# A change to a kernel

A Trainium2 kernel in Tile for eight cores. Each change is traced through the code before it is run; then its result is given, and at the end why.

## The inputs

From the reference program:

~~~python
kernel_name = 'mk_vit_tower_cls_d1_tok_img2048_r4_5ffa75'
~~~

The reference program's inputs, by name, type and shape, before any split over the cores:

~~~text
x: bfloat16 [8, 256, 64, 2]
cls_tok: bfloat16 [1, 1, 512]
L0_tok_log_dt: bfloat16 [256]
L0_tok_B_ri: bfloat16 [256, 64, 2]
L0_tok_inv_A_real: bfloat16 [256, 64]
L0_tok_A_imag: bfloat16 [256, 64]
L0_attn_c_attn_w: bfloat16 [576, 512]
L0_attn_c_attn_b: bfloat16 [576]
L0_attn_c_proj_w: bfloat16 [512, 512]
L0_attn_c_proj_b: bfloat16 [512]
L0_ffn_router_w: bfloat16 [32, 512]
L0_ffn_expert_bias: bfloat16 [32]
L0_ffn_gate_w: bfloat16 [32, 256, 512]
L0_ffn_up_w: bfloat16 [32, 256, 512]
L0_ffn_down_w: bfloat16 [32, 512, 256]
L0_ffn_shared_gate_w: bfloat16 [256, 512]
L0_ffn_shared_up_w: bfloat16 [256, 512]
L0_ffn_shared_down_w: bfloat16 [512, 256]
~~~

## The kernel

This version passes the check below. Parts that the changes do not touch are left out, as marked.

~~~python
import concourse.bass as bass
import concourse.tile as tile
from concourse import mybir
from concourse.libnrt import PhysicalAddress, get_dma_mask_from_physical, logical_to_physical_core_id
from concourse.masks import make_identity
F32 = mybir.dt.float32
BF = mybir.dt.bfloat16
F16 = mybir.dt.float16
I32 = mybir.dt.int32
U32 = mybir.dt.uint32
AF = mybir.ActivationFunctionType
OP = mybir.AluOpType
AX = mybir.AxisListType
GROUPS = [list(range(8))]
ALL = ("core_a", "core_b", "hbm")
MASKV = -30000.0
def input_shard_spec():
    return {
        "x": (None, ALL, None, None),
        "L0_tok_log_dt": (ALL,),
        "L0_tok_B_ri": (ALL, None, None),
        "L0_tok_inv_A_real": (ALL, None),
        "L0_tok_A_imag": (ALL, None),
        "L0_ffn_gate_w": (ALL, None, None),
        "L0_ffn_up_w": (ALL, None, None),
        "L0_ffn_down_w": (ALL, None, None),
    }
def bc(ap, axis, n):
    a = ap.unsqueeze(axis)
    shape = list(a.shape)
    shape[axis] = n
    return a.to_broadcast(shape)
class K:
    pass
class InOrder:
    def __init__(self, tc, eng, last=None):
        self.tc, self.eng, self.last = tc, eng, last
    def __getattr__(self, name):
        def call(*a, **kw):
            i = getattr(self.eng, name)(*a, **kw)
            if self.last is not None:
                self.tc.add_manual_dep(i.ins, self.last.ins.name, mybir.DependencyInfo(
                    mybir.DependencyClass.NoSync, mybir.DependencyReason.DATA), reason="issue order")
            self.last = i
            return i
        return call
def setup(k):
    nc, cp = k.nc, k.cp
    k.ident = cp.tile([128, 128], BF, name="ident")
    make_identity(nc, k.ident[:])
    k.ones = cp.tile([128, 128], BF, name="ones")
    nc.vector.memset(k.ones[:], 1.0)
    k.oned = cp.tile([128, 128], BF, name="oned")
    nc.vector.memset(k.oned[:], 1.0 / 512)
    k.zero = cp.tile([128, 512], BF, name="zero")
    nc.gpsimd.memset(k.zero[:], 0.0)
def masks(k):
    nc, cp = k.nc, k.cp
    G = k.gq
    k.mask_t = cp.tile([128, 128], BF, name="mask_t")
# ... lines 61 to 63 left out
    k.mask_q = cp.tile([128, 128], BF, name="mask_q")
# ... lines 65 to 67 left out
    k.mq2 = cp.tile([128, 256], BF, name="mq2")
# ... lines 69 to 71 left out
    k.mt2 = cp.tile([128, 256], BF, name="mt2")
# ... lines 73 to 75 left out
    k.row5 = cp.tile([14, 128], BF, name="row5")
# ... lines 77 to 79 left out
def selectors(k):
    nc, cp = k.nc, k.cp
    G = k.gq
    k.sel = cp.tile([128, 4, 128], BF, name="sel")
# ... lines 84 to 87 left out
    k.jm = cp.tile([128, 4], BF, name="jm")
# ... lines 89 to 93 left out
def transposes(k, pieces, evac, tag="pst", after=None):
    nc = k.nc
    ps = k.pst.tile([128, 1024], BF, name=tag)
    for i, (src, rows, cols) in enumerate(pieces):
        t = nc.tensor.transpose(ps[0:cols, i * 128:i * 128 + rows], src, k.ident[0:rows, 0:rows])
        if after is not None:
            k.tc.add_manual_dep(t.ins, after.ins.name, mybir.DependencyInfo(
                mybir.DependencyClass.NoSync, mybir.DependencyReason.DATA), reason="issue order")
    evac(ps)
def load_weights(k):
    nc, cp, ins = k.nc, k.cp, k.ins
    w = ins["L0_attn_c_attn_w"]
    k.wq_n = k.stg.tile([128, 4, 512], BF, name="wq_n")
    nc.sync.dma_start(out=k.wq_n[:], in_=w[0:512, :].rearrange("(a p) d -> p a d", p=128))
    k.wkv_n = k.stg.tile([64, 512], BF, name="wkv_n")
    nc.sync.dma_start(out=k.wkv_n[:], in_=w[512:576, :])
    k.wp_n = k.stg.tile([128, 4, 512], BF, name="wp_n")
    nc.sync.dma_start(out=k.wp_n[:], in_=ins["L0_attn_c_proj_w"].rearrange("(a p) d -> p a d", p=128))
    k.rw_n = k.stg.tile([32, 512], BF, name="rw_n")
    nc.sync.dma_start(out=k.rw_n[:], in_=ins["L0_ffn_router_w"][:, :])
    b = ins["L0_attn_c_attn_b"]
    k.bias_n = k.stg.tile([20, 128], BF, name="bias_n")
# ... lines 116 to 120 left out
    k.ebias = cp.tile([128, 32], BF, name="ebias")
    nc.sync.dma_start(out=k.ebias[:], in_=ins["L0_ffn_expert_bias"][:].partition_broadcast(128))
    k.g_n, k.u_n, k.d_n = [], [], []
    for e in range(5):
        g = k.stg.tile([128, 2, 512], BF, name=f"g_n{e}")
        u = k.stg.tile([128, 2, 512], BF, name=f"u_n{e}")
        d = k.stg.tile([128, 4, 256], BF, name=f"d_n{e}")
# ... lines 128 to 136 left out
def prep_attn_weights(k):
    nc, cp = k.nc, k.cp
    ident = k.ident
    k.bT = cp.tile([128, 20], F32, name="bT")
    def ev(ps):
        nc.scalar.copy(out=k.bT[:, 0:14], in_=ps[:, 0:14])
    transposes(k, [(k.bias_n[0:14, :], 14, 128)], ev)
    k.wqT = cp.tile([128, 4, 512], BF, name="wqT")
    k.wpT = cp.tile([128, 4, 512], BF, name="wpT")
    for dst, src in ((k.wqT, k.wq_n), (k.wpT, k.wp_n)):
        for kp in range(2):
            def ev(ps, dst=dst, kp=kp):
                nc.scalar.copy(out=dst[:, 2 * kp:2 * kp + 2, :].rearrange("p a m -> p (a m)"), in_=ps[:])
            transposes(k, [(src[:, a, (2 * kp + kk) * 128:(2 * kp + kk + 1) * 128], 128, 128)
                           for kk in range(2) for a in range(4)], ev, ("pst", "pse")[kp])
    k.wk4 = cp.tile([128, 4, 4, 32], BF, name="wk4")
    k.wv4 = cp.tile([128, 4, 4, 32], BF, name="wv4")
    def ev(ps):
        v = ps[:, 0:512].rearrange("p (a m) -> p a m", a=4)
        nc.scalar.copy(out=k.wk4[:], in_=bc(v[:, :, 0:32], 2, 4))
        nc.scalar.copy(out=k.wv4[:], in_=bc(v[:, :, 32:64], 2, 4))
    transposes(k, [(k.wkv_n[:, a * 128:(a + 1) * 128], 64, 128) for a in range(4)], ev)
    k.rwT = cp.tile([128, 4, 33], BF, name="rwT")
    def ev(ps):
        nc.scalar.copy(out=k.rwT[:, :, 0:32], in_=ps[:, 0:512].rearrange("p (a m) -> p a m", a=4)[:, :, 0:32])
    transposes(k, [(k.rw_n[:, a * 128:(a + 1) * 128], 32, 128) for a in range(4)], ev)
    nc.gpsimd.memset(k.rwT[:, :, 32:33], 1.0 / 512)
    k.rws = cp.tile([128, 32], F32, name="rws")
    ps = k.psm.tile([128, 512], F32, name="mm")
    for kt in range(4):
        nc.tensor.matmul(ps[:, 0:32], lhsT=k.ones[:], rhs=k.rwT[:, kt, 0:32], start=(kt == 0), stop=(kt == 3))
    nc.scalar.copy(out=k.rws[:], in_=ps[:, 0:32])
def prep_expert(k, e, after=None, evac_after=None, parts="gud"):
    nc, cp = k.nc, k.cp
    if e == 0:
        k.gTa = cp.tile([128, 4, 4, 256], BF, name="gTa")
        k.uTa = cp.tile([128, 4, 4, 256], BF, name="uTa")
        k.dTa = cp.tile([128, 4, 2, 512], BF, name="dTa")
    if e < 4:
        gT, uT, dT = k.gTa[:, e], k.uTa[:, e], k.dTa[:, e]
    elif "g" in parts:
        gT = cp.tile([128, 4, 256], BF, name="gTs")[:]
        uT = cp.tile([128, 4, 256], BF, name="uTs")[:]
        dT = cp.tile([128, 2, 512], BF, name="dTs")[:]
    else:
        gT, uT, dT = k.ew[e]
    for part, tag, dst, src in (("g", "pst", gT, k.g_n[e]), ("u", "pse", uT, k.u_n[e])):
        def ev(ps, dst=dst):
            nc.scalar.copy(out=dst.rearrange("p a m -> p (a m)"), in_=ps[:])
# ... lines 186 to 188 left out
    def ev(ps):
        c = nc.scalar.copy(out=dT.rearrange("p a m -> p (a m)"), in_=ps[:])
        if evac_after is not None:
            k.tc.add_manual_dep(c.ins, evac_after.ins.name, mybir.DependencyInfo(
                mybir.DependencyClass.NoSync, mybir.DependencyReason.DATA), reason="issue order")
# ... lines 194 to 197 left out
def s4_loads(k):
    nc, ins, sp = k.nc, k.ins, k.s4p
    x = ins["x"]
    xn = sp.tile([128, 2, 128], BF, name="xn")
    pn = sp.tile([128, 128], BF, name="pn")
    nc.vector.memset(pn[:], 0.0)
    dtt = sp.tile([128, 16], BF, name="dtt")
# ... lines 205 to 218 left out
def s4(k):
    nc, ins = k.nc, k.ins
    sp = k.s4p
    tc = k.tc
    V, G, A = nc.vector, nc.gpsimd, nc.scalar
    xn, pn, dtt = k.xn, k.pn, k.dtt
    pp = k.pst.tile([128, 1024], BF, name="pst")
# ... lines 226 to 231 left out
    par = sp.tile([128, 3, 64], F32, name="par")
    V.tensor_copy(out=par[:], in_=pp[:, 0:384].rearrange("p (a m) -> p a m", a=3)[:, :, 0:64])
    px = k.pst.tile([128, 1024], BF, name="pse")
# ... lines 235 to 239 left out
    C = sp.tile([128, 2, 128], F32, name="C")
    V.tensor_copy(out=C[:].rearrange("p r (cc m) -> p (r cc) m", cc=2),
                  in_=px[:, 0:512].rearrange("p (a m) -> p a m", a=4)[:, :, 0:64])
    invA, Aim, Br, Bi = par[:, 0, 0:16], par[:, 0, 16:32], par[:, 1, 32:48], par[:, 2, 32:48]
    t = sp.tile([128, 24, 16], F32, name="t")
    T = lambda i: t[:, i, :]
    dt, ea, u, v, D, rD, one_u, u2, v2, zr, zi = [T(i) for i in range(11)]
    A.activation(out=dt, in_=dtt[:], func=AF.Exp)
    A.activation(out=ea, in_=invA, func=AF.Exp)
    V.scalar_tensor_tensor(out=u, in0=dt, scalar=0.5, in1=ea, op0=OP.mult, op1=OP.mult)
    V.scalar_tensor_tensor(out=v, in0=dt, scalar=0.5, in1=Aim, op0=OP.mult, op1=OP.mult)
    V.tensor_scalar(out=one_u, in0=u, scalar1=1.0, scalar2=None, op0=OP.add)
    V.tensor_mul(out=v2, in0=v, in1=v)
    V.tensor_mul(out=u2, in0=one_u, in1=one_u)
    V.tensor_add(out=D, in0=u2, in1=v2)
    V.reciprocal(out=rD, in_=D)
    a0, a1, a2, a3, a4, a5, a6, a7 = [T(i) for i in range(11, 19)]
    V.tensor_scalar(out=a0, in0=u, scalar1=-1.0, scalar2=1.0, op0=OP.mult, op1=OP.add)
    V.tensor_mul(out=a0, in0=a0, in1=one_u)
    V.tensor_sub(out=a0, in0=a0, in1=v2)
    Q = sp.tile([128, 2, 65, 16], F32, name="Q")
    V.memset(Q[:, 0, 0, :], 1.0)
    V.memset(Q[:, 1, 0, :], 0.0)
    V.tensor_mul(out=Q[:, 0, 1, :], in0=a0, in1=rD)
    V.scalar_tensor_tensor(out=Q[:, 1, 1, :], in0=v, scalar=2.0, in1=rD, op0=OP.mult, op1=OP.mult)
    sc = a1
    V.scalar_tensor_tensor(out=sc, in0=dt, scalar=2.0, in1=rD, op0=OP.mult, op1=OP.mult)
# ... lines 267 to 274 left out
    Ct = sp.tile([128, 2, 8, 16], F32, name="Ct")
    tmp = sp.tile([128, 4, 8, 16], F32, name="ctmp")
# ... lines 277 to 285 left out
    q1 = sp.tile([128, 4, 32, 16], F32, name="q1")
    def cmul(or_, oi_, ar, ai, br, bi, t4, im=None):
        im = im or V
        im.tensor_mul(out=t4[2], in0=ar, in1=bi)
        im.tensor_mul(out=t4[3], in0=ai, in1=br)
        V.tensor_mul(out=t4[0], in0=ar, in1=br)
        V.tensor_mul(out=t4[1], in0=ai, in1=bi)
        V.tensor_sub(out=or_, in0=t4[0], in1=t4[1])
        V.tensor_add(out=oi_, in0=t4[2], in1=t4[3])
    def level(lv, im=None):
        m = 1 << lv
        cmul(Q[:, 0, m + 1:2 * m + 1], Q[:, 1, m + 1:2 * m + 1], Q[:, 0, 1:m + 1], Q[:, 1, 1:m + 1],
             bc(Q[:, 0, m, :], 1, m), bc(Q[:, 1, m, :], 1, m), [q1[:, i, 0:m] for i in range(4)], im)
    for lv in range(5):
        level(lv)
    V = InOrder(tc, V)
    G = InOrder(tc, G)
    P = sp.tile([128, 2, 8, 16], F32, name="P")
    pq = sp.tile([128, 4, 4, 16], F32, name="pq")
# ... lines 305 to 311 left out
    W = sp.tile([128, 2, 8, 8, 16], F32, name="W")
    wt = sp.tile([128, 2, 8, 8, 16], F32, name="wt")
# ... lines 314 to 319 left out
    V.tensor_mul(out=W[:, 0], in0=cr, in1=pr)
    V.tensor_mul(out=q1[:, 0], in0=Qa[0], in1=Qa[2])
    V.tensor_mul(out=q1[:, 1], in0=Qa[1], in1=Qa[3])
    V.tensor_sub(out=Q[:, 0, 33:65], in0=q1[:, 0], in1=q1[:, 1])
    V.tensor_sub(out=W[:, 0], in0=W[:, 0], in1=wt[:, 0])
    G.tensor_mul(out=wt[:, 1], in0=ci, in1=pr)
    V.tensor_add(out=Q[:, 1, 33:65], in0=q1[:, 2], in1=q1[:, 3])
    V.tensor_mul(out=W[:, 1], in0=cr, in1=pi)
    V.scalar_tensor_tensor(out=W[:, 1], in0=W[:, 1], scalar=-1.0, in1=wt[:, 1], op0=OP.mult, op1=OP.subtract)
# ... lines 329 to 331 left out
    pk = [k.psa.tile([128, 8, 8, 8], F32, name=f"acc{i}") for i in range(2)]
# ... lines 333 to 338 left out
    send = [sp.tile([128, 8, 4, 16], F32, name=f"send{a2}") for a2 in range(2)]
    recv = [sp.tile([128, 8, 4, 16], F32, name=f"recv{hh}") for hh in range(2)]
# ... lines 341 to 355 left out
    hT = k.ap.tile([128, 4, 257], F32, name="hT")
    hb = k.ap.tile([128, 4, 257], BF, name="hb")
    sq = k.ap.tile([128, 4, 257], BF, name="sq")
    V = nc.vector
    cls = k.bT[:, 10:14].unsqueeze(2)
    V.tensor_copy(out=hT[:, :, 0:1], in_=cls)
    V.tensor_copy(out=hb[:, :, 0:1], in_=cls)
    A.activation(out=sq[:, :, 0:1], in_=cls, func=AF.Square)
    def place(t, hh):
        return t[:, :, 1:257].rearrange("p k (r x h) -> p k r x h", r=8, x=2)[:, :, :, hh, :]
    for hh in range(2):
        rv = recv[hh][:].rearrange("p r k h -> p k r h")
        V.tensor_copy(out=place(hb, hh), in_=rv)
# ... lines 369 to 374 left out
def layernorm(k, hT, out, pool, hb, sq, warm=0):
    nc = k.nc
    V, A, G, T = InOrder(k.tc, nc.vector), nc.scalar, k.gq, nc.tensor
    s1 = k.psa.tile([128, 512], F32, name="acc0")
    s2 = k.psa.tile([128, 512], F32, name="acc1")
    for kt in range(4):
        T.matmul(s1[:, 0:257], lhsT=k.oned[:], rhs=hb[:, kt, :], start=(kt == 0), stop=(kt == 3))
    for kt in range(4):
        last = T.matmul(s2[:, 0:257], lhsT=k.oned[:], rhs=sq[:, kt, :], start=(kt == 0), stop=(kt == 3))
    if warm:
        W = InOrder(k.tc, T, last)
        wm = k.psm.tile([128, 512], F32, name="mm")
        for _ in range(warm):
            W.matmul(wm[:], lhsT=k.ident[:], rhs=k.zero[:], start=True, stop=True)
    m = pool.tile([128, 257], F32, name="ln_m")
    V.tensor_copy(out=m[:], in_=s1[:, 0:257])
    d = pool.tile([128, 4, 257], F32, name="ln_d")
    G.tensor_sub(out=d[:, 2:4], in0=hT[:, 2:4], in1=bc(m[:], 1, 2))
    m2 = pool.tile([128, 257], F32, name="ln_m2")
    V.tensor_mul(out=m2[:], in0=m[:], in1=m[:])
    var = pool.tile([128, 257], F32, name="ln_var")
    V.tensor_sub(out=var[:], in0=s2[:, 0:257], in1=m2[:])
    V.tensor_scalar(out=var[:], in0=var[:], scalar1=0.0, scalar2=1e-5, op0=OP.max, op1=OP.add)
    A.activation(out=var[:], in_=var[:], func=AF.Ln)
    rstd = pool.tile([128, 257], F32, name="ln_rstd")
    A.activation(out=rstd[:], in_=var[:], func=AF.Exp, scale=-0.5)
    V.tensor_sub(out=d[:, 0:2], in0=hT[:, 0:2], in1=bc(m[:], 1, 2))
    for i in (0, 2):
        V.tensor_mul(out=out[:, i:i + 2], in0=d[:, i:i + 2], in1=bc(rstd[:], 1, 2))
    return W.last if warm else last
def attention(k, hT, hb, sq, rT, rb, rl, rq):
    nc = k.nc
    ap = k.ap
    V, G, A, T = nc.vector, nc.gpsimd, nc.scalar, nc.tensor
    SC = 32 ** -0.5
    hn = ap.tile([128, 4, 257], BF, name="hn")
# ... lines 411 to 414 left out
    qT = ap.tile([128, 4, 257], BF, name="qT")
    k4 = ap.tile([128, 257], BF, name="k4")
    v4 = ap.tile([128, 3, 128], BF, name="v4")
    ps = k.psm.tile([128, 512], F32, name="mm")
    for kt in range(4):
        T.matmul(ps[:, 0:257], lhsT=k.wk4[:, kt].rearrange("p a f -> p (a f)"), rhs=hn[:, kt, :], start=(kt == 0), stop=(kt == 3))
    A.activation(out=k4[:], in_=ps[:, 0:257], func=AF.Identity, bias=k.bT[:, 4:5])
    for m in range(4):
        ps = k.psm.tile([128, 512], F32, name="mm")
        for kt in range(4):
# ... lines 425 to 429 left out
    for i, (p0, n) in enumerate(((0, 128), (128, 128), (256, 1))):
        ps = k.psm.tile([128, 512], F32, name="mm")
        for kt in range(4):
# ... lines 433 to 435 left out
        V.tensor_copy(out=v4[0:n, i, :], in_=ps[0:n, 0:128])
    qC = ap.tile([128, 4, 4], BF, name="qC")
    V.tensor_mul(out=qC[:], in0=bc(qT[:, :, 256], 2, 4), in1=bc(k.jm[:], 1, 4))
    mx = ap.tile([128, 2, 4, 32], BF, name="mx")
    G.memset(mx[:], 0.0)
    RT = [slice(32 * j, 32 * j + 32) for j in range(4)]
    def bank(shape, mask):
        ps = k.psm.tile(shape, F32, name="mm")
        T.matmul(ps[:], lhsT=k.ident[:], rhs=bc(mask, 1, shape[1]), start=True, stop=False)
        return ps
    for jj in ((0, 1), (2, 3)):
        ps = {j: bank([128, 4, 128], k.mask_q[:]) for j in jj}
        for kt in range(4):
# ... lines 449 to 463 left out
    k.ew.append(prep_expert(k, 4, mid, parts="gu"))
    nmT = ap.tile([128, 2, 128], BF, name="nmT")
    pt = k.psm.tile([128, 1024], BF, name="mm")
    for qt in range(2):
        mid = T.transpose(pt[:, qt * 128:(qt + 1) * 128], mx[:, qt].rearrange("p a b -> p (a b)"), k.ident[:])
    V.tensor_scalar(out=nmT[:], in0=pt[:, 0:256].rearrange("p (a b) -> p a b", a=2), scalar1=-1.0, scalar2=None, op0=OP.mult)
    prep_expert(k, 4, mid, parts="d")
    E0 = [ap.tile([128, 4, 256], BF, name=f"E0_{j}") for j in range(4)]
    E1 = [ap.tile([128, 4, 128], BF, name=f"E1_{j}") for j in range(4)]
    nmf = nmT[:].rearrange("p a b -> p (a b)")
    ctxT = ap.tile([128, 4, 257], BF, name="ctxT")
    def scores0(kp):
        for jj in ((0, 1), (2, 3)):
            ps = {j: bank([128, 2, 256], k.mt2[:]) for j in jj}
            for kk in range(2):
                kt = 2 * kp + kk
                for j in jj:
                    T.matmul(ps[j][:, kk, :], lhsT=k4[RT[j], 0:128], rhs=qT[RT[j], kt, 0:256], start=False, stop=False)
                for j in jj:
                    T.matmul(ps[j][:, kk, :], lhsT=k.sel[RT[j], kt, :], rhs=nmf[RT[j]], start=False, stop=(kk == 1))
            for j in jj:
                A.activation(out=E0[j][:, 2 * kp:2 * kp + 2, :], in_=ps[j][:], func=AF.Exp, scale=SC)
    def scores1():
        for jj in ((0, 1), (2, 3)):
            ps = {j: bank([128, 4, 128], k.mask_t[:]) for j in jj}
            for kt in range(4):
                for j in jj:
                    T.matmul(ps[j][:, kt, :], lhsT=k4[RT[j], 128:256], rhs=qT[RT[j], kt, 128:256], start=False, stop=False)
                for j in jj:
                    T.matmul(ps[j][:, kt, :], lhsT=k.sel[RT[j], kt, :], rhs=nmT[RT[j], 1, :], start=False, stop=(kt == 3))
            for j in jj:
                A.activation(out=E1[j][:], in_=ps[j][:], func=AF.Exp, scale=SC)
    def context(kp):
        pc, pd = [k.psm.tile([128, 2, 256], F32, name="mm") if kp else k.psa.tile([128, 2, 256], F32, name=f"acc{i}")
                  for i in range(2)]
        for dst, w0, w1 in ((pd, k.ones[:, 0:32], k.ones[:, 0:32]), (pc, v4[:, 0, 0:32], v4[:, 1, 0:32])):
            for j, s in enumerate(RT):
                T.matmul(dst[s], lhsT=w0, rhs=E0[j][:, 2 * kp:2 * kp + 2, :], start=True, stop=False)
            for j, s in enumerate(RT):
                T.matmul(dst[s, :, 128:256], lhsT=w1, rhs=E1[j][:, 2 * kp:2 * kp + 2, :], start=False, stop=True)
        ld = ap.tile([128, 2, 256], F32, name=f"ld{kp}")
        A.activation(out=ld[:], in_=pd[:], func=AF.Ln)
        A.activation(out=ld[:], in_=ld[:], func=AF.Exp, scale=-1.0)
        V.tensor_mul(out=ctxT[:, 2 * kp:2 * kp + 2, 0:256], in0=pc[:], in1=ld[:])
# ... lines 508 to 510 left out
    psC = k.psm.tile([128, 512], F32, name="mm")
    T.matmul(psC[0:16, 0:257], lhsT=qC[:].rearrange("p a b -> p (a b)"), rhs=k4[:], start=True, stop=True)
    mxC = ap.tile([16, 4], F32, name="mxC")
    V.reduce_max(out=mxC[:, 0:1], in_=psC[0:16, 0:257], axis=AX.X)
    V.tensor_scalar(out=mxC[:, 1:2], in0=mxC[:, 0:1], scalar1=-SC, scalar2=None, op0=OP.mult)
    eC = ap.tile([16, 257], F32, name="eC")
    A.activation(out=eC[:], in_=psC[0:16, 0:257], func=AF.Exp, bias=mxC[:, 1:2], scale=SC, accum_out=mxC[:, 2:3])
    V.reciprocal(out=mxC[:, 3:4], in_=mxC[:, 2:3])
    pC = ap.tile([16, 257], BF, name="pC")
    V.tensor_scalar(out=pC[:], in0=eC[:], scalar1=mxC[:, 3:4], scalar2=None, op0=OP.mult)
    pCT = ap.tile([128, 3, 16], BF, name="pCT")
    pt = k.psm.tile([128, 1024], BF, name="mm")
    for i, (p0, n) in enumerate(((0, 128), (128, 128), (256, 1))):
        T.transpose(pt[0:n, i * 16:(i + 1) * 16], pC[:, p0:p0 + n], k.ident[0:16, 0:16])
    V.tensor_copy(out=pCT[:, 0:2], in_=pt[:, 0:32].rearrange("p (a b) -> p a b", a=2))
    V.tensor_copy(out=pCT[0:1, 2], in_=pt[0:1, 32:48])
    context(0)
    context(1)
    psC = k.psm.tile([128, 512], F32, name="mm")
    for i, n in enumerate((128, 128, 1)):
        T.matmul(psC[:, 0:16], lhsT=v4[0:n, i, :], rhs=pCT[0:n, i, :], start=(i == 0), stop=(i == 2))
    cC = ap.tile([128, 4, 4], F32, name="cC")
    V.tensor_mul(out=cC[:], in0=psC[:, 0:16].rearrange("p (a b) -> p a b", a=4), in1=bc(k.jm[:], 1, 4))
    with nc.allow_low_precision("one head of four is not zero"):
        V.reduce_sum(out=ctxT[:, :, 256], in_=cC[:], axis=AX.X)
    for m in range(4):
        ps = k.psm.tile([128, 512], F32, name="mm")
        for kt in range(4):
            T.matmul(ps[:, 0:257], lhsT=k.wpT[:, kt, m * 128:(m + 1) * 128], rhs=ctxT[:, kt, :], start=(kt == 0), stop=(kt == 3))
        V.scalar_tensor_tensor(out=rT[:, m, :], in0=ps[:, 0:257], scalar=k.bT[:, 6 + m:7 + m], in1=hT[:, m, :],
                               op0=OP.add, op1=OP.add)
# ... lines 542 to 547 left out
def router(k, pool, rT, rb, rl, rq, hn2):
    nc = k.nc
    ap = k.ap
    T, G = nc.tensor, nc.gpsimd
    V, A = InOrder(k.tc, nc.vector), InOrder(k.tc, nc.scalar)
    lr = ap.tile([128, 3, 34], F32, name="lr")
    G.memset(lr[:, 2, :], 0.0)
    sm = ap.tile([128, 3], F32, name="sm")
    G.memset(sm[:], 1.0)
    ps_ = pool.tile([128, 8, 3, 4], F32, name="p_send")
    k.prl = pool.tile([128, 8, 12], F32, name="prl")
    G.memset(ps_[:], 0.0)
    s1 = k.psa.tile([128, 512], F32, name="acc0")
    s2 = k.psa.tile([128, 512], F32, name="acc1")
# ... lines 562 to 565 left out
    ps = k.psm.tile([128, 512], F32, name="mm")
    pv = ps[:, 0:102].rearrange("p (a b) -> p a b", a=3)
    for i, (p0, n) in enumerate(((1, 128), (129, 128), (0, 1))):
        for src in (rb, rl):
            for kt in range(4):
                T.matmul(pv[0:n, i, 0:33], lhsT=src[:, kt, p0:p0 + n], rhs=k.rwT[:, kt, :],
                         start=(src is rb and kt == 0), stop=(src is rl and kt == 3))
        for kt in range(4):
            T.matmul(pv[0:n, i, 33:34], lhsT=rq[:, kt, p0:p0 + n], rhs=k.oned[:, 0:1], start=(kt == 0), stop=(kt == 3))
    m = ap.tile([128, 257], F32, name="ln_m")
    A.copy(out=m[:], in_=s1[:, 0:257])
    m2 = ap.tile([128, 257], F32, name="ln_m2")
    A.activation(out=m2[:], in_=s1[:, 0:257], func=AF.Square)
    d = ap.tile([128, 4, 257], F32, name="ln_d")
    G.tensor_sub(out=d[:, 2:4], in0=rT[:, 2:4], in1=bc(m[:], 1, 2))
    V.tensor_copy(out=lr[:, 0:2], in_=pv[:, 0:2])
    V.tensor_copy(out=lr[0:1, 2], in_=pv[0:1, 2])
    st = ap.tile([128, 3], F32, name="st")
    V.tensor_mul(out=st[:], in0=lr[:, :, 32], in1=lr[:, :, 32])
    V.tensor_sub(out=st[:], in0=lr[:, :, 33], in1=st[:])
    V.tensor_scalar(out=st[:], in0=st[:], scalar1=0.0, scalar2=1e-5, op0=OP.max, op1=OP.add)
    A.activation(out=st[:], in_=st[:], func=AF.Ln)
    A.activation(out=st[:], in_=st[:], func=AF.Exp, scale=-0.5)
    var = ap.tile([128, 257], F32, name="ln_var")
    V.tensor_sub(out=var[:], in0=s2[:, 0:257], in1=m2[:])
    lg = ap.tile([128, 3, 32], F32, name="lg")
# ... lines 592 to 595 left out
    ab = ap.tile([128, 3, 32], F32, name="ab")
    A.activation(out=ab[:], in_=lg[:], func=AF.Abs)
    A.activation(out=ab[:], in_=ab[:], func=AF.Exp, scale=-1.0)
    A.activation(out=ab[:], in_=ab[:], func=AF.Ln, bias=1.0)
    A.activation(out=var[:], in_=var[:], func=AF.Ln)
    V.tensor_sub(out=d[:, 0:2], in0=rT[:, 0:2], in1=bc(m[:], 1, 2))
    V.scalar_tensor_tensor(out=ab[:], in0=lg[:], scalar=0.0, in1=ab[:], op0=OP.max, op1=OP.add)
    V.tensor_scalar(out=ab[:], in0=ab[:], scalar1=1e-36, scalar2=None, op0=OP.max)
    sc = ap.tile([128, 3, 32], F32, name="sc")
    A.activation(out=sc[:], in_=ab[:], func=AF.Ln)
    A.activation(out=sc[:], in_=sc[:], func=AF.Exp, scale=0.5)
    rstd = ap.tile([128, 257], F32, name="ln_rstd")
    A.activation(out=rstd[:], in_=var[:], func=AF.Exp, scale=-0.5)
    G.tensor_mul(out=hn2[:, 2:4], in0=d[:, 2:4], in1=bc(rstd[:], 1, 2))
    bi = ap.tile([128, 3, 32], F32, name="bi")
    V.tensor_add(out=bi[:], in0=sc[:], in1=bc(k.ebias[:], 1, 3))
    m8 = ap.tile([128, 3, 8], F32, name="m8")
    p = ap.tile([128, 3, 32], F32, name="p")
# ... lines 614 to 623 left out
    V.tensor_mul(out=hn2[:, 0:2], in0=d[:, 0:2], in1=bc(rstd[:], 1, 2))
    return ps_
def ffn_act(k, pool, gT, uT, rhs_of, n, tag, T):
    nc = k.nc
    V, A = nc.vector, nc.scalar
    act = pool.tile([128, 2, 512], BF, name=f"act{tag}")
    for it in range(2):
        pg = k.psm.tile([128, 512], F32, name="mm")
        pu = k.psm.tile([128, 512], F32, name="mm")
        for dst, w in ((pg, gT), (pu, uT)):
            for kt in range(4):
                T.matmul(dst[:, 0:n], lhsT=w(kt, it), rhs=rhs_of(kt), start=(kt == 0), stop=(kt == 3))
        g = pool.tile([128, 512], BF, name=f"gc{tag}")
        u = pool.tile([128, 512], BF, name=f"uc{tag}")
        V.tensor_scalar(out=g[:, 0:n], in0=pg[:, 0:n], scalar1=7.0, scalar2=-7.0, op0=OP.min, op1=OP.max)
        A.activation(out=g[:, 0:n], in_=g[:, 0:n], func=AF.Silu)
        V.tensor_scalar(out=u[:, 0:n], in0=pu[:, 0:n], scalar1=7.0, scalar2=-7.0, op0=OP.min, op1=OP.max)
        V.tensor_mul(out=act[:, it, 0:n], in0=g[:, 0:n], in1=u[:, 0:n])
    return act
def shared_gates(k, pool, hn2):
    nc = k.nc
    T = InOrder(k.tc, nc.tensor, k.counts)
    gT, uT, _ = k.ew[4]
    out = []
    for it in range(2):
        for x, w in enumerate((gT, uT)):
            ps = k.psm.tile([128, 512], F32, name="mm") if it else k.psa.tile([128, 512], F32, name=f"acc{x}")
            for kt in range(4):
                T.matmul(ps[:, 0:257], lhsT=w[:, kt, it * 128:(it + 1) * 128], rhs=hn2[:, kt, :], start=(kt == 0), stop=(kt == 3))
            g = pool.tile([128, 257], BF, name=f"sg{it}{x}")
            nc.scalar.copy(out=g[:], in_=ps[:, 0:257])
            out.append(g)
    wm = k.psa.tile([128, 512], F32, name="acc0")
    for _ in range(4):
        T.matmul(wm[:], lhsT=k.ident[:], rhs=k.zero[:], start=True, stop=True)
    return out
def shared_act(k, act, gates):
    nc, V = k.nc, k.vo
    for g in gates:
        V.tensor_scalar(out=g[:], in0=g[:], scalar1=7.0, scalar2=-7.0, op0=OP.min, op1=OP.max)
    for it in range(2):
        nc.scalar.activation(out=gates[2 * it][:], in_=gates[2 * it][:], func=AF.Silu)
NJ = 17
NA = 18
CH = 3
NV = 20
TRASH = 2056
PROWS = 35 * 128
def moe_setup(k):
    nc, cp = k.nc, k.cp
    G = k.gq
    k.xall = nc.dram_tensor("xall", [2056, 512], BF)
    k.part = nc.dram_tensor("part", [PROWS, 512], BF)
    k.tri = cp.tile([128, 128], BF, name="tri")
# ... lines 678 to 680 left out
    k.rst = cp.tile([128, 4, NJ], F32, name="rst")
    G.memset(k.rst[:], 1.0)
    G.memset(k.rst[:, :, 0:1], 0.0)
    def iota(name, shape, dt, pattern, base=0, cm=0):
        t = cp.tile(shape, dt, name=name)
        G.iota(t[:], pattern=pattern, base=base, channel_multiplier=cm, allow_small_or_imprecise_dtypes=True)
        return t
    k.iob = iota("iob", [128, 128, NJ], F16, [[1, 128], [0, NJ]])
    k.ioa = iota("ioa", [128, NA, NJ], F16, [[1, NA], [0, NJ]])
    k.ids = iota("ids", [128, NJ], F16, [[128, NJ]], cm=1)
    k.trash = iota("trash", [128, NA], F32, [[128, NA]], base=TRASH, cm=1)
    k.ones32 = cp.tile([128, 4], F32, name="ones32")
    G.memset(k.ones32[:], 1.0)
    k.lim = iota("lim", [128, 4, 5], F32, [[0, 4], [128 * CH, 5]], base=128 * CH)
    k.iov = iota("iov", [128, NV, 3], F32, [[1, NV], [0, 3]])
    w = NV * CH + NA
    k.vidx = cp.tile([128, w], U32, name="vidx")
    G.memset(k.vidx[:], 0)
    k.vpw = cp.tile([128, w], F32, name="vpw")
    G.memset(k.vpw[:], 0.0)
    k.vsct = iota("vsct", [128, 5, NA], U32, [[0, 5], [128, NA]], base=TRASH, cm=1)
def build_index(k, mp, prl):
    nc = k.nc
    V, A, G, T = nc.vector, nc.scalar, nc.gpsimd, nc.tensor
    p4 = mp.tile([128, 4, NJ], F32, name="p4")
# ... lines 706 to 710 left out
    mk = mp.tile([128, 4, NJ], BF, name="mk")
    V.tensor_scalar(out=mk[:], in0=p4[:], scalar1=0.0, scalar2=None, op0=OP.is_gt)
    pi = k.psm.tile([128, 512], F32, name="mm")
    mkf = mk[:].rearrange("p e j -> p (e j)")
    T.matmul(pi[:, 0:68], lhsT=k.tri[:], rhs=mkf, start=True, stop=True)
    pt = k.psm.tile([128, 512], F32, name="mm")
    k.counts = T.matmul(pt[:, 0:68], lhsT=k.ones[:], rhs=mkf, start=True, stop=True)
    inc = mp.tile([128, 4, NJ], F32, name="inc")
    V.tensor_tensor_scan(out=inc[:].rearrange("p e j -> p (e j)"), data0=k.rst[:].rearrange("p e j -> p (e j)"),
                         data1=pt[:, 0:68], initial=0.0, op0=OP.mult, op1=OP.add)
    pos = mp.tile([128, 4, NJ], F32, name="pos")
# ... lines 722 to 724 left out
    off = mp.tile([128, 4, NJ], F32, name="off")
    V.tensor_scalar(out=off[:], in0=mk[:], scalar1=-4096.0, scalar2=4096.0, op0=OP.mult, op1=OP.add)
    V.tensor_add(out=pos[:], in0=pos[:], in1=off[:])
    posi = mp.tile([128, 4, NJ], I32, name="posi")
    V.tensor_copy(out=posi[:], in_=pos[:])
    bi = mp.tile([128, 4, NJ], I32, name="posbi")
    V.tensor_scalar(out=bi[:], in0=posi[:], scalar1=127, scalar2=None, op0=OP.bitwise_and)
    ai = mp.tile([128, 4, NJ], I32, name="posai")
    V.tensor_scalar(out=ai[:], in0=posi[:], scalar1=7, scalar2=None, op0=OP.arith_shift_right)
    pb = mp.tile([128, 4, NJ], F16, name="posb")
    V.tensor_copy(out=pb[:], in_=bi[:])
    pa = mp.tile([128, 4, NJ], F16, name="posa")
    V.tensor_copy(out=pa[:], in_=ai[:])
    p16 = mp.tile([128, 4, NJ], F16, name="p16")
    V.tensor_copy(out=p16[:], in_=p4[:])
    k.inc, k.vo = inc, V
    k.idx, k.sct, k.pw = [], [], []
    k.pa, k.pb, k.p16 = pa, pb, p16
def chunk_layout(k, mp):
    nc = k.nc
    V, inc = k.vo, k.inc
    ge = mp.tile([128, 4, 5], F32, name="ge")
    V.tensor_tensor(out=ge[:], in0=bc(inc[:, :, 16], 2, 5), in1=k.lim[:], op=OP.is_gt)
    ov = mp.tile([128, 4], F32, name="ov")
    V.reduce_sum(out=ov[:], in_=ge[:], axis=AX.X)
    cum = mp.tile([128, 4], F32, name="cum")
    V.tensor_tensor_scan(out=cum[:], data0=k.ones32[:], data1=ov[:], initial=0.0, op0=OP.mult, op1=OP.add)
    gv = mp.tile([128, NV, 3], F32, name="gv")
    V.tensor_tensor(out=gv[:], in0=k.iov[:], in1=bc(cum[:, 0:3], 1, NV), op=OP.is_ge)
    ev = mp.tile([128, NV], F32, name="ev")
    V.reduce_sum(out=ev[:], in_=gv[:], axis=AX.X)
    k.evi = mp.tile([128, NV], I32, name="evi")
    V.tensor_copy(out=k.evi[:], in_=ev[:])
    k.cumi = mp.tile([128, 4], I32, name="cumi")
    V.tensor_copy(out=k.cumi[:], in_=cum[:])
def expert_index(k, mp, e, between=None, after=None, T=None):
    nc = k.nc
    V, A = nc.vector, nc.scalar
    T = T or nc.tensor
    pa, pb, p16 = k.pa, k.pb, k.p16
    Vn, V = V, k.vo
    ob = mp.tile([128, 128, NJ], F16, name=f"ob{e}")
    V.tensor_tensor(out=ob[:], in0=bc(pb[:, e], 1, 128), in1=k.iob[:], op=OP.is_equal)
    if between is not None:
        between()
    ra = mp.tile([128, 2, NA, NJ], F16, name=f"ra{e}")
    eq = mp.tile([128, NA, NJ], F16, name=f"eq{e}")
    V.tensor_tensor(out=eq[:], in0=bc(pa[:, e], 1, NA), in1=k.ioa[:], op=OP.is_equal)
    V.tensor_mul(out=ra[:, 0], in0=eq[:], in1=bc(k.ids[:], 1, NA))
    V.tensor_mul(out=ra[:, 1], in0=eq[:], in1=bc(p16[:, e], 1, NA))
    if e == 0:
        chunk_layout(k, mp)
    if after is not None:
        after()
    V = Vn
    ps = k.psm.tile([128, 512], F32, name="mm")
    for j in range(NJ):
        k.index_mm = T.matmul(ps[:, 0:2 * NA], lhsT=ob[:, :, j], rhs=ra[:, :, :, j].rearrange("p q a -> p (q a)"),
                 start=(j == 0), stop=(j == NJ - 1))
    pw = mp.tile([128, NA], F32, name=f"pw{e}")
    A.copy(out=pw[:], in_=ps[:, NA:2 * NA])
    idx = mp.tile([128, NA], U32, name=f"idx{e}")
    A.copy(out=idx[:], in_=ps[:, 0:NA])
    sf = mp.tile([128, NA], F32, name=f"sf{e}")
    V.scalar_tensor_tensor(out=sf[:], in0=pw[:], scalar=0.0, in1=k.trash[:], op0=OP.is_le, op1=OP.mult)
    sct = mp.tile([128, NA], U32, name=f"sct{e}")
    V.tensor_add(out=sct[:], in0=sf[:], in1=ps[:, 0:NA])
    start = 0 if e == 0 else nc.values_load(k.cumi[0:1, e - 1:e], engines=(mybir.EngineType.DVE,), min_val=0, max_val=15)
    vs = k.vsct[:].rearrange("p a b -> p (a b)")
    for dst, src_ in ((k.vidx[:], idx), (vs, sct), (k.vpw[:], pw)):
        V.tensor_copy(out=dst[:, bass.ds(start * CH, NA - CH)], in_=src_[:, CH:NA])
    k.idx.append(idx)
    k.sct.append(sct)
    k.pw.append(pw)
def gather(k, pool, cols):
    nc = k.nc
    xg = []
    for idx, _, _ in cols:
        g = pool.tile([128, 512], BF, name="xg")
        nc.gpsimd.indirect_dma_start(out=g[:], out_offset=None, in_=k.xall[:, :],
                                     in_offset=bass.IndirectOffsetOnAxis(ap=idx, axis=0))
        xg.append(g)
    return xg
def chunk_rows(k, pool, xg, T, engines="VAV"):
    nc = k.nc
    xt = pool.tile([128, 4, 512], BF, name="xt")
    pt = [k.pst.tile([128, 1024], BF, name=n) for n in ("pst", "pse")]
    for i in range(CH):
        ps = pt[i % 2][:, 512 * (i // 2):512 * (i // 2) + 512]
        for kt in range(4):
            T.transpose(ps[:, kt * 128:(kt + 1) * 128], xg[i][:, kt * 128:(kt + 1) * 128], k.ident[:])
        c = (nc.scalar.copy if engines[i] == "A" else nc.vector.tensor_copy)(
            out=xt[:, :, i * 128:(i + 1) * 128], in_=ps.rearrange("p (a m) -> p a m", a=4))
        if engines[i] == "V":
            k.xt_last = c
    return xt
def chunk_down(k, pool, cols, act, dT, T):
    nc, tc = k.nc, k.tc
    prev = []
    for i, (_, sct, pw) in enumerate(cols):
        po = k.psa.tile([128, 512], F32, name=f"acc{i % 2}")
        for it in range(2):
            T.matmul(po[:], lhsT=act[:, it, i * 128:(i + 1) * 128], rhs=dT(it), start=(it == 0), stop=(it == 1))
        y = pool.tile([128, 512], BF, name="y")
        nc.scalar.activation(out=y[:], in_=po[:], func=AF.Copy, scale=pw)
        s = nc.gpsimd.indirect_dma_start(out=k.part[:, :], out_offset=bass.IndirectOffsetOnAxis(ap=sct, axis=0),
                                         in_=y[:], in_offset=None, compute_op=OP.add)
        for q in prev:
            tc.declare_no_dep(s.ins, q.ins.name, reason="the rows of one expert are distinct")
        prev.append(s)
def first_cols(k, e):
    return [(k.idx[e][:, a:a + 1], k.sct[e][:, a:a + 1], k.pw[e][:, a:a + 1]) for a in range(CH)]
def first_weights(k, e):
    gT, uT, dT = k.ew[e]
    return (lambda kt, it: gT[:, kt, it * 128:(it + 1) * 128], lambda kt, it: uT[:, kt, it * 128:(it + 1) * 128],
            lambda it: dT[:, it, :])
def further_cols(k, v):
    vs = k.vsct[:].rearrange("p a b -> p (a b)")
    return [(k.vidx[:, c:c + 1], vs[:, c:c + 1], k.vpw[:, c:c + 1]) for c in range(CH * v, CH * v + CH)]
def further_weights(k, v):
    e = k.nc.values_load(k.evi[0:1, v:v + 1], engines=(mybir.EngineType.PE,), min_val=0, max_val=3)
    def one(t, kt, lo, hi):
        return t[:, bass.ds(e, 1), kt, lo:hi].rearrange("p o m -> p (o m)")
    return (lambda kt, it: one(k.gTa, kt, it * 128, it * 128 + 128), lambda kt, it: one(k.uTa, kt, it * 128, it * 128 + 128),
            lambda it: one(k.dTa, it, 0, 512))
def further_chunk(k, pool, v, xg):
    T = k.nc.tensor
    gT, uT, dT = further_weights(k, v)
    xt = chunk_rows(k, pool, xg, T)
    chunk_down(k, pool, further_cols(k, v), ffn_act(k, pool, gT, uT, lambda kt: xt[:, kt, 0:128 * CH], 128 * CH, "", T), dT, T)
def agather(k, out, in_, pattern, **kw):
    with k.tc.collective(replica_groups=GROUPS, shared_outs=[out], sems=1) as cc:
        (rs,) = cc.sems
        inc = cc.remote_dma_broadcast_einops(out, in_, remote_sem=rs, **pattern)
        cc.wait_inc(rs, inc, acquire=[out])
def moe(k, hn2, rb, out):
    nc, tc, ap = k.nc, k.tc, k.ap
    V, A, G, T = nc.vector, nc.scalar, nc.gpsimd, nc.tensor
    with tc.sbuf_pool(name="moe", bufs=1) as mp, tc.sbuf_pool(name="moe2", bufs=2) as mp2, \
            tc.sbuf_pool(name="moe6", bufs=6) as mp6:
        class PL:
            @staticmethod
            def tile(shape, dt, name):
                return (mp6 if name in ("xg", "y") else mp2).tile(shape, dt, name=name)
        prl = k.prl
        rows = [k.ap.tile([128, 512], BF, name=f"rows{t}") for t in range(2)]
        for t in range(2):
            pr = k.pst.tile([128, 1024], BF, name=("pst", "pse")[t])
            for kt in range(4):
                T.transpose(pr[:, kt * 128:(kt + 1) * 128], hn2[:, kt, 1 + t * 128:129 + t * 128], k.ident[:])
            A.copy(out=rows[t][:], in_=pr[:, 0:512])
        xv = [k.xall[1024 * t:1024 * t + 1024, :].rearrange("(r p) d -> r p d", r=8) for t in range(2)]
        pc = k.pst.tile([128, 1024], BF, name="pst")
        for kt in range(4):
            T.transpose(pc[0:1, kt * 128:(kt + 1) * 128], hn2[:, kt, 0:1], k.ident[:])
        rowc = mp.tile([1, 512], BF, name="rowc")
        A.copy(out=rowc[:], in_=pc[0:1, 0:512])
        nc.sync.dma_start(out=k.xall[2048:2049, :], in_=rowc[:])
        with tc.collective(replica_groups=GROUPS, shared_outs=[prl[:]] + xv, sems=3) as cc:
            inc = [cc.remote_dma_broadcast_einops(prl[:], k.ps[:].rearrange("p s t e -> p s (t e)").rearrange("p s f -> p (s f)"),
                                                  remote_sem=cc.sems[2], rearrange="R p (S f) -> S p R f")]
            for t in range(2):
                inc.append(cc.remote_dma_broadcast_einops(xv[t], rows[t][:], remote_sem=cc.sems[t], repeat="R p d -> S R p d"))
            cc.wait_inc(cc.sems[2], inc[0], acquire=[prl[:]])
            for t in range(2):
# ... lines 890 to 892 left out
        act = mp.tile([128, 2, 512], BF, name="acts")
        def shared_mul():
            for it in range(2):
                k.vo.tensor_mul(out=act[:, it, 0:257], in0=gates[2 * it][:], in1=gates[2 * it + 1][:])
        expert_index(k, mp, 0, lambda: shared_act(k, act, gates), shared_mul)
        dT = k.ew[4][2]
        xg = [gather(k, PL, first_cols(k, 0))]
        base = mp.tile([128, 2, 512], F32, name="base")
        basec = mp.tile([1, 512], F32, name="basec")
        TB = InOrder(tc, T, k.index_mm)
        for i, (p0, n) in enumerate(((1, 128), (129, 128), (0, 1))):
            po = k.psa.tile([128, 512], F32, name=f"acc{i % 2}")
            for it in range(2):
                TB.matmul(po[0:n, :], lhsT=act[:, it, p0:p0 + n], rhs=dT[:, it, :], start=(it == 0), stop=False)
            for kt in range(4):
                TB.matmul(po[0:n, kt * 128:(kt + 1) * 128], lhsT=rb[:, kt, p0:p0 + n], rhs=k.ident[:], start=False, stop=(kt == 3))
            A.copy(out=base[:, i, :] if i < 2 else basec[:], in_=po[0:n, :])
        expert_index(k, mp, 1)
        xg.append(gather(k, PL, first_cols(k, 1)))
        TC = InOrder(tc, T, k.index_mm)
        xt = chunk_rows(k, PL, xg[0], TC, "AVA")
        for i in range(6):
            k.vo.last = k.xt_last
            gT, uT, dT = first_weights(k, i) if i < 4 else further_weights(k, i - 4)
            act = ffn_act(k, PL, gT, uT, lambda kt: xt[:, kt, 0:128 * CH], 128 * CH, "", TC)
            if i < 2:
                expert_index(k, mp, 2 + i, T=TC)
            if i < 4:
                xg.append(gather(k, PL, first_cols(k, i + 2) if i < 2 else further_cols(k, i - 2)))
            if i < 5:
                xt = chunk_rows(k, PL, xg[i + 1], TC)
            chunk_down(k, PL, first_cols(k, i) if i < 4 else further_cols(k, i - 4), act, dT, TC)
        nov = nc.values_load(k.cumi[0:1, 3:4], min_val=0, max_val=NV)
        def more(v, step):
            with tc.If(nov > v):
                for i in range(v, min(v + step, NV)):
                    further_chunk(k, PL, i, gather(k, PL, further_cols(k, i)))
                if v + step < NV:
                    more(v + step, 4)
        more(2, 2)
        red = [mp.tile([128, 8, 512], BF, name=f"red{t}") for t in range(2)]
        allc = mp.tile([8, 512], BF, name="allc")
        allf = [mp.tile([128, 8, 512], BF, name=f"allf{t}") for t in range(2)]
        fins = [mp.tile([128, 512], BF, name=f"fin{t}") for t in range(2)]
        wm = k.psa.tile([128, 512], F32, name="acc0")
        for _ in range(16):
            T.matmul(wm[:], lhsT=k.ident[:], rhs=k.zero[:], start=True, stop=True)
        with tc.collective(replica_groups=GROUPS, sems=7,
                           shared_outs=[red[0][:], red[1][:], allc[:], allf[0][:], allf[1][:]]) as cc:
# ... lines 942 to 944 left out
            finc = mp.tile([1, 512], BF, name="finc")
            for t in range(2):
                if t == 1:
                    cc.wait_inc(cc.sems[2], incc, acquire=[allc[:]])
                    po = k.psm.tile([128, 512], F32, name="mm")
                    T.matmul(po[0:1, :], lhsT=k.ones[0:8, 0:1], rhs=allc[:], start=True, stop=True)
                    V.tensor_add(out=finc[:], in0=po[0:1, :], in1=basec[:])
                cc.wait_inc(cc.sems[t], inc[t], acquire=[red[t][:]])
                po = k.psm.tile([128, 512], F32, name="mm")
                for r in range(8):
                    T.matmul(po[:], lhsT=k.ident[:], rhs=red[t][:, r, :], start=(r == 0), stop=(r == 7))
                V.tensor_add(out=fins[t][:], in0=po[:], in1=base[:, t, :])
                for arm in tc.SwitchCoreId([mybir.EngineType.Pool]):
                    rank = arm.logical % 8
# ... lines 959 to 968 left out
            with tc.If(k.pid == 0):
                for t in range(2):
                    for h in range(2):
                        (nc.sync if h else nc.scalar).dma_start(
                            out=out[4 * h:4 * h + 4, 1 + t * 128:129 + t * 128, :].rearrange("c p d -> p c d"),
                            in_=allf[t][:, 4 * h:4 * h + 4, :])
                nc.sync.dma_start(out=out[:, 0:1, :].rearrange("c o d -> o c d"), in_=bc(finc[:], 1, 8))
def kernel(tc, ins, outs):
    nc = tc.nc
    k = K()
    k.tc, k.nc, k.ins = tc, nc, ins
    k.pid = nc.partition_id()
    nc.scalar.preload_act_table_set("natural_log_exp_and_others")
    with tc.sbuf_pool(name="const", bufs=1) as cp, tc.sbuf_pool(name="attn", bufs=1) as ap, \
            tc.psum_pool(name="pst", bufs=1) as pst, tc.psum_pool(name="psm", bufs=4) as psm, \
            tc.psum_pool(name="psa", bufs=1) as psa:
        k.cp, k.pst, k.psm, k.psa = cp, pst, psm, psa
        rT = ap.tile([128, 4, 257], F32, name="rT")
        rb, rl, rq = [ap.tile([128, 4, 257], BF, name=n) for n in ("rb", "rl", "rq")]
        hn2 = ap.tile([128, 4, 257], BF, name="hn2")
        with tc.sbuf_pool(name="att", bufs=1) as k.ap:
            with tc.sbuf_pool(name="stg", bufs=1) as k.stg:
# ... lines 991 to 995 left out
                attention(k, hT, hb, sq, rT, rb, rl, rq)
            z = nc.sync.dma_start(out=k.part[:, :].rearrange("(a p) d -> p a d", p=128), in_=bc(k.zero[:], 1, PROWS // 128))
            tc.add_manual_dep(z.ins, k.hb_done.ins.name,
                              mybir.DependencyInfo(mybir.DependencyClass.Sync, mybir.DependencyReason.DATA),
# ... lines 1000 to 1004 left out
~~~

## The check

Each version is built for the chip and then run in the instruction-level simulator with its race detector on. The run must end, and the outputs must be finite and agree with the reference within bounds. A version can fail by a data race, a semaphore race, a deadlock, NaN or inf, wrong values, a read of memory that it has not written, or a refusal by the build. The simulator fills memory that was never written with NaN and refuses most reads of bytes that still belong to an earlier tile. Tile gives a tile its slot at its first write; tiles of one tag take their slots in the order in which the code first writes them, while other ready work may be reordered; a deadlock over slots is found when the kernel is built.

## Change 1, to the kernel above

~~~diff
--- before.py
+++ after.py
@@ -812,9 +812,13 @@
     for i in range(CH):
         ps = pt[i % 2][:, 512 * (i // 2):512 * (i // 2) + 512]
         for kt in range(4):
-            T.transpose(ps[:, kt * 128:(kt + 1) * 128], xg[i][:, kt * 128:(kt + 1) * 128], k.ident[:])
+            t = T.transpose(ps[:, kt * 128:(kt + 1) * 128], xg[i][:, kt * 128:(kt + 1) * 128], k.ident[:])
+            if i == 2:
+                k.tc.declare_no_dep(t.ins, first.ins.name, reason="the other half of the bank")
         c = (nc.scalar.copy if engines[i] == "A" else nc.vector.tensor_copy)(
             out=xt[:, :, i * 128:(i + 1) * 128], in_=ps.rearrange("p (a m) -> p a m", a=4))
+        if i == 0:
+            first = c
         if engines[i] == "V":
             k.xt_last = c
     return xt
@@ -822,7 +826,7 @@
     nc, tc = k.nc, k.tc
     prev = []
     for i, (_, sct, pw) in enumerate(cols):
-        po = k.psa.tile([128, 512], F32, name=f"acc{i % 2}")
+        po = k.psm.tile([128, 512], F32, name="mm") if i == 2 else k.psa.tile([128, 512], F32, name=f"acc{i}")
         for it in range(2):
             T.matmul(po[:], lhsT=act[:, it, i * 128:(i + 1) * 128], rhs=dT(it), start=(it == 0), stop=(it == 1))
         y = pool.tile([128, 512], BF, name="y")
@@ -907,10 +911,16 @@
             for kt in range(4):
                 TB.matmul(po[0:n, kt * 128:(kt + 1) * 128], lhsT=rb[:, kt, p0:p0 + n], rhs=k.ident[:], start=False, stop=(kt == 3))
             A.copy(out=base[:, i, :] if i < 2 else basec[:], in_=po[0:n, :])
+        wm = k.psa.tile([128, 512], F32, name="acc1")
+        for _ in range(3):
+            TB.matmul(wm[:], lhsT=k.ident[:], rhs=k.zero[:], start=True, stop=True)
         expert_index(k, mp, 1)
         xg.append(gather(k, PL, first_cols(k, 1)))
         TC = InOrder(tc, T, k.index_mm)
         xt = chunk_rows(k, PL, xg[0], TC, "AVA")
+        wm = k.psa.tile([128, 512], F32, name="acc0")
+        for _ in range(3):
+            TC.matmul(wm[:], lhsT=k.ident[:], rhs=k.zero[:], start=True, stop=True)
         for i in range(6):
             k.vo.last = k.xt_last
             gT, uT, dT = first_weights(k, i) if i < 4 else further_weights(k, i - 4)
~~~

### Trace

1. The diff, in order.
 - `chunk_rows`, transposes: for `i == 2`, each transpose gets `declare_no_dep(t.ins, first.ins.name)`. This touches tags "pst" and "pse", each a [128,1024] BF tile of 2048 bytes per partition.
 - `chunk_rows`, copies: `first = c` at `i == 0`, the copy that evacuates piece 0.
 - `chunk_down`: piece 2's accumulator moves from "acc0" in `psa` to "mm" in `psm` (bufs=4). Pieces 0 and 1 keep acc0 and acc1.
 - `moe`: three warm matmuls through `TB` into a new "acc1" tile.
 - `moe`: three warm matmuls through `TC` into a new "acc0" tile, after the first `chunk_rows`.

2. Names and operands. `first` is bound in trip `i == 0` and read only in trip `i == 2`, so it always exists. `k.zero` is [128,512] BF, filled in `setup`; `k.ident` is [128,128] BF. The warm outputs are [128,512] F32, 2048 bytes, one bank. `declare_no_dep` already takes `s.ins, q.ins.name` in `chunk_down`, and the new call has the same form. Each operand is legal for TensorE.

3. PSUM space. `pst` holds two tags at one buffer: 2 banks. `psm` holds "mm" at 4: 4 banks. `psa` holds acc0 and acc1: 2 banks. The total is 8 and no tag is new, so the moved accumulator costs no bank.

4. Can piece 2's "mm" tile cause a slot deadlock? Code order of "mm" in trip i=0 of the main loop is: `ffn_act` pg, pu, pg, pu (four), then `expert_index(2)` one, then `chunk_down` piece 2 one. The fifth takes pg's slot after `V.tensor_scalar(out=g...)` reads it. The sixth takes the first pu's slot after its clamp. These clamps depend on earlier matmuls of the same `TC` chain. In trips 2 to 5 there is no index tile, so piece 2 is the fifth. The ACT copy that frees piece 2, `activation(out=y[:], in_=po[:]...)`, waits only on its two matmuls. In `further_chunk` the order is again four plus one. No cycle forms.

5. Do the warm tiles create one? acc1 is first written by base trip i=1, then the warm tile, then `chunk_down` piece 1. acc0 goes base trips 0 and 2, the `TC` warm tile, then `chunk_down` piece 0. The acc1 warm matmuls follow TB's last base matmul and need acc1 freed by `A.copy(out=base[:, 1, :]...)`. The acc0 warm matmuls need `A.copy(... basec ...)`. Neither copy depends on anything later in the `TC` chain. `TC` starts from `k.index_mm` of expert 1, and that chain does not have to precede TB's warm work. Nobody reads the warm tiles, so no stale value escapes, and each later accumulator begins with `start=(it == 0)`. This closes.

6. The removed edge. With CH = 3, `ps = pt[i % 2][:, 512 * (i // 2):512 * (i // 2) + 512]` gives:
 - i=0: the pst tile, columns 0..511, bytes 0..1023;
 - i=1: the pse tile, bytes 0..1023;
 - i=2: the pst tile, columns 512..1023, bytes 1024..2047.
 Pieces 0 and 2 share one 2 KiB bank on all 128 partitions, hence all four quadrants. Their bytes are disjoint.

7. Which accesses does the removed edge concern? The copy of piece 0 reads that bank: on ACT in the first call ("AVA"), on DVE in the others ("VAV"). The transposes of piece 2 write it from TensorE. The Trainium skill's PSUM page states that a TensorE write and a VectorE or ScalarE read of one bank × quadrant at once raise `PSUM_COLLISION`, disjoint columns included, with no arbitration in hardware. "The other half of the bank" is therefore not a separate resource.

8. Does another line still order the two? Piece 2's transposes read `xg[2]`, written by a Pool gather issued earlier; that waits on DMA, not on copy 0. The `TC` chain puts them behind piece 1's transposes, which write pse and need only `xg[1]` and the earlier pse tile's release. None of these waits on copy 0. `xt` is written by copies and is not an input of a transpose. Tile's bank-level dependency was the edge that supplied the wait, and all four transposes (kt 0..3) now drop it. Nothing else visible restores it.

9. Timing by hand, first call. Piece 0's four transposes end; the ACT copy of 512 elements can then start and needs, by the skill's ScalarE figures, about 186 + 427 ns. Piece 1's four transposes, 128 columns each, take about 220 to 430 ns at the matmul issue gap. Piece 2's transposes then become ready, inside the copy's span whenever the copy starts promptly. For calls 2 to 6 the DVE copy reads PSUM at no more than 2 elements per cycle, and DVE may be busy with `expert_index`, delaying copy 0 further into piece 2's writes. The order is unconstrained in all calls, and overlap is likely in several.

10. Reuse after that. The next call's pst tile takes its slot after release of the old one, which depends on all accessors, copy 0 included. Piece 2's own copy still waits for piece 2's transposes. Only the one pair is exposed.

11. Weighing. The slot and space changes close. The remaining fault is the unordered PE write against the ACT or DVE read in one bank, present on every `chunk_rows` call. The race detector should report it as a bank conflict before any wrong value can be compared. The residual doubt is whether the detector counts by bank or only by byte; by bytes alone the version would pass.

Verdict before the run: it fails with a data race (chance of passing: 20 in 100).

### Result

The version failed with a data race.

~~~text
concourse.bass_interp.WorkerRaceCondition: Worker process crashed during simulation: 1 (exit code 1), 2 (exit code 1), 3 (exit code 1), 4 (exit code 1), 7 (exit code 1), 8 (exit code 1)
Worker 1 raised bass_rust.PsumBankConflict: PSUM bank conflict (core 0): PE WRITE(pst_1466) and the earlier Activation READ(pst_1466) both use PSUM bank 0, partitions 0-31, and nothing orders them: the earlier instruction is Activation instruction #91 and engine PE is only synchronized with Activation instructions through #87. Two engines may not access one 2048-byte PSUM bank within the same 32-partition quadrant at the same time, reads included and whether or not their bytes overlap (here partitions 0-127 on Activation and 0-127 on PE): the bank is one single-ported RAM per partition and the [cut]
Prior Instruction I-1472 : ACT TensorCopy wait:S[PE_88]>=604 out=[dt.bfloat16@xt_1465_set:[[2048, 128], [512, 4], [1, 128]]] in=[dt.bfloat16@pst_1466_set:[[1024, 128], [1, 512]]]  update:S[Activation_88]++1 layer=timed_kernel
Current Instruction I-1478 :  PE Matmult out=[dt.bfloat16@pst_1466_set+512:[[1024, 128], [1, 128]]] in=[dt.bfloat16@ident_147_set:[[128, 128], [1, 128]], dt.bfloat16@xg_1373_set:[[512, 128], [1, 128]]] start_tensor_calc=True stop_tensor_calc=True is_transpose=True tile_size=(128, 128) tile_position=(0, 0) ldweights=False  layer=timed_kernel
Prior Instruction Traceback:
File "kernel.py", line 1013, in kernel
moe(k, hn2, rb, outs[0])
File "kernel.py", line 920, in moe
xt = chunk_rows(k, PL, xg[0], TC, "AVA")
~~~

## Trying a fix

Steps 6 to 8 found this fault. I-1472 is piece 0's ACT copy, instruction #91, and I-1478 is a piece 2 transpose at pst_1466+512; PE has seen Activation only through #87. Because `declare_no_dep` drops a necessary wait, piece 2 needs its own bank.

~~~diff
--- before.py
+++ after.py
@@ -810,14 +810,11 @@
     xt = pool.tile([128, 4, 512], BF, name="xt")
     pt = [k.pst.tile([128, 1024], BF, name=n) for n in ("pst", "pse")]
+    pt.append(k.psm.tile([128, 1024], BF, name="mm"))
     for i in range(CH):
-        ps = pt[i % 2][:, 512 * (i // 2):512 * (i // 2) + 512]
+        ps = pt[i][:, 0:512]
         for kt in range(4):
-            t = T.transpose(ps[:, kt * 128:(kt + 1) * 128], xg[i][:, kt * 128:(kt + 1) * 128], k.ident[:])
-            if i == 2:
-                k.tc.declare_no_dep(t.ins, first.ins.name, reason="the other half of the bank")
+            T.transpose(ps[:, kt * 128:(kt + 1) * 128], xg[i][:, kt * 128:(kt + 1) * 128], k.ident[:])
         c = (nc.scalar.copy if engines[i] == "A" else nc.vector.tensor_copy)(
             out=xt[:, :, i * 128:(i + 1) * 128], in_=ps.rearrange("p (a m) -> p a m", a=4))
-        if i == 0:
-            first = c
         if engines[i] == "V":
             k.xt_last = c
~~~

Each piece now has its own bank while live, so piece 2 does not wait for copy 0, and any reuse of a slot keeps Tile's waits. PSUM stays at 8 banks. The new risk is one more "mm" tile per `chunk_rows`, but its copy needs only its transposes, and the older "mm" tiles are freed by clamps and copies of earlier matmuls. No slot cycle appears. A fault in the warm tiles could still have been hidden. Chance of passing: 88 in 100.

The patched version passed the check.

The run confirms that piece 2 in its own "mm" bank cures the fault and that no slot deadlock follows. It was not run on a chip. The overlap of piece 2's transposes with copy 0 is kept; one of four "mm" slots is taken per call. The forecast's "its copy needs only its transposes" is false: the copy also writes `xt`, a tag with two buffers, so it can wait for earlier readers. "The older "mm" tiles are freed by clamps and copies" leaves out the index tile, which `V.tensor_add(out=sct[:], ...)` also reads. Nor did piece 2 need its own bank, as was said before the run: without `declare_no_dep`, Tile's wait on copy 0 orders the pair in the shared bank, as in the version before the change. No run tested the warm tiles alone.

## Why change 1 failed

The deciding rule, in the Trainium skill's PSUM page, is per bank and 32-partition quadrant, reads included, whether or not the bytes overlap. Before the change, the wait that Tile draws between two engines on one bank protected these lines. On a chip, if the two overlap in time, the skill page gives `PSUM_COLLISION`, status 1004 and wrong data read; not run there.

The trace in hindsight. The forecast was right. Steps 6 to 8 decided it, and they hold. The result settles step 11's doubt, whether the detector counts by bank or by byte: by bank. Three side statements are false, without effect. Step 1 says the edit of the transposes touches tags "pst" and "pse"; for `i == 2`, `pt[i % 2]` is the pst tile alone, and `first` reads that tile too. Step 4 says the activation of piece 2 "waits only on its two matmuls"; it also reads `pw` and writes `y`, a tag with six buffers filled three per trip, so from trip 2 it waits on an earlier scatter as well. Step 5 says "acc1 is first written by base trip i=1"; `s4`, `layernorm` and `shared_gates` write an acc1 tile earlier. Step 9's overlap times are estimates, not run. The patched version passed, so no second fault was hidden behind the first.

To carry over. When a change declares no dependency between two engines' accesses to PSUM, compare bank and 32-partition quadrant rather than bytes, and look for another wait that orders the two.
